# A change to a kernel

A Trainium2 kernel in raw Bass. Each change is traced through the code before it is run; then its result is given, and at the end why.

## The inputs

From the reference program:

~~~python
kernel_name = 'mk_conv_attn_hybrid_d2_conv_nchw96_2a633c'
~~~

The reference program's inputs, by name, type and shape:

~~~text
x: float32 [32, 96, 56, 56]
L0_conv_w1: float32 [576, 96, 1, 1]
L0_conv_g1: float32 [576]
L0_conv_b1: float32 [576]
L0_conv_w2: float32 [576, 1, 3, 3]
L0_conv_g2: float32 [576]
L0_conv_b2: float32 [576]
L0_conv_w3: float32 [96, 576, 1, 1]
L0_conv_g3: float32 [96]
L0_conv_b3: float32 [96]
L1_attn_w1: float32 [192, 96]
L1_attn_bn1_gamma: float32 [192]
L1_attn_bn1_beta: float32 [192]
L1_attn_bn1_mean: float32 [192]
L1_attn_bn1_var: float32 [192]
L1_attn_r: float32 [192, 192]
L1_attn_i: float32 [192, 192]
L1_attn_rb: float32 [192]
L1_attn_ib: float32 [192]
L1_attn_w2: float32 [96, 192]
L1_attn_bn2_gamma: float32 [96]
L1_attn_bn2_beta: float32 [96]
L1_attn_bn2_mean: float32 [96]
L1_attn_bn2_var: float32 [96]
L1_ffn_W1: float32 [384, 96]
L1_ffn_b1: float32 [384]
L1_ffn_W2: float32 [96, 384]
L1_ffn_b2: float32 [96]
~~~

## The kernel

This version passes the check below. Parts that the changes do not touch are left out, as marked.

~~~python
from contextlib import ExitStack
import numpy as np
import concourse.bass as bass
from concourse import mybir
ALU = mybir.AluOpType
ACT = mybir.ActivationFunctionType
AX = mybir.AxisListType
F32 = mybir.dt.float32
F16 = mybir.dt.float16
F8 = mybir.dt.float8e5
C = 96
PL = 576
GRP = 5
W = 56
TOK = W * W
PW = W + 2
ROWS = 8
CH = ROWS * W
NCH = TOK // CH
H = 192
HID = 384
MT = HID // 128
KH = W // 2 + 1
KP = 32
NJ = W // 2
TP = 2 * W
EPS = 1e-5
UN = PL // 64
SL = W // 2 + 1
# ... lines 30 to 37 stand in the diff
        return
    eng.wait_ge(sem, value)
def tables():
    n1, p2 = np.divmod(np.arange(TP), 2)
    k1 = np.arange(KH)
    t1 = np.zeros((TP, NJ, 2, 2, KP))
    t4 = np.zeros((2, 2, KP, NJ, W, 2))
    half = np.where((k1 == 0) | (k1 == KH - 1), 0.5, 1.0)[:, None]
    for j in range(NJ):
        for b in range(2):
            n = 56 * n1 + 2 * j + b
            th = 2 * np.pi * ((n[:, None] * k1[None]) % TOK) / TOK
            on = (p2 == b)[:, None]
            t1[:, j, b, 0, :KH] = np.cos(th) * on
            t1[:, j, b, 1, :KH] = -np.sin(th) * on
            n = 56 * np.arange(W) + 2 * j + b
            th = 2 * np.pi * ((k1[:, None] * n[None]) % TOK) / TOK
            t4[b, 0, :KH, j, :, b] = np.cos(th) * half
            t4[b, 1, :KH, j, :, b] = -np.sin(th) * half
    k2 = np.arange(W)
    n2 = 2 * np.arange(NJ)[None, :] + np.arange(2)[:, None]
    th = 2 * np.pi * ((n2[:, :, None] * k2) % W) / W
    co, si = np.cos(th) / W, np.sin(th) / W
    g2 = np.zeros((2, 2, NJ, 2, W))
    g2[:, 0, :, 0], g2[:, 0, :, 1] = co, -si
    g2[:, 1, :, 0], g2[:, 1, :, 1] = si, co
    g3 = np.zeros((2, W, 2, 2, NJ))
    ct, st = co.transpose(2, 0, 1), si.transpose(2, 0, 1)
# ... lines 66 to 78 left out
def build(nc, x4, cw1, g1, b1, cw2, g2, b2, cw3, g3, b3, aw1, bn1g, bn1b, bn1m, bn1v, ar, ai, arb, aib,
# ... lines 80 to 85 left out
    z2_d = nc.dram_tensor("z2_scratch", (NP, 4, 128, 9, 2 * QN), F32, kind="Internal").ap()
    z3_d = nc.dram_tensor("z3_scratch", (NB, C, TOK), F32, kind="Internal").ap()
    t_d = nc.dram_tensor("t_scratch", (NB, C, TOK), F32, kind="Internal").ap()
    a_d = nc.dram_tensor("a_scratch", (NB, 128, NJ, H), F32, kind="Internal").ap()
    c_d = nc.dram_tensor("c_scratch", (NB, KP, 4, NJ, C), F32, kind="Internal").ap()
    keep = ExitStack()
    with keep:
        def sb(name, shape, dt=F32, ctx=keep):
            return ctx.enter_context(nc.sbuf_tensor(name, shape, dt))
        def sem(name, ctx=keep):
            return ctx.enter_context(nc.semaphore(name))
# ... lines 97 to 103 left out
        fq1 = sb("fq1", [C, HID], F8)
        fq2 = sb("fq2", [128, MT, C], F8)
        fqb1 = sb("fqb1", [128, MT])
        fqb2 = sb("fqb2", [C, 1])
        epsc = sb("epsc", [128, 1])
        early = keep.enter_context(ExitStack())
        ident = sb("ident", [128, 128], ctx=early)
        ones = sb("ones", [C, 128], ctx=early)
        t1e = sb("t1e", [C, 640], ctx=early)
        w3T = sb("w3T", [128, GRP, C], ctx=early)
        w2t = sb("w2t", [128, UN, 9], ctx=early)
        lane = sb("lane", [128, 34], ctx=early)
        alpha = sb("alpha", [128, 3], ctx=early)
        bnp1 = sb("bnp1", [128, 2, UN], ctx=early)
        bnp = sb("bnp", [128, 2, GRP], ctx=early)
        bnp3 = sb("bnp3", [C, 2], ctx=early)
        s1 = sb("s1", [128, 2, UN], ctx=early)
        s1m = sb("s1m", [128, 2, 2, UN], ctx=early)
        s2 = sb("s2", [128, 2, GRP], ctx=early)
        def bn_finish(dve, link, mean, var, gamma, beta, al, out_s, out_b, tmp, s_var, s_std, base):
            link(nc.vector.tensor_scalar(tmp[0], var, al, al, ALU.mult, ALU.mult))
            nc.vector.tensor_scalar(tmp[0], tmp[0], EPS, None, ALU.add).then_inc(s_var, 1)
            dve.wait_ge(s_std, base + 1)
            link(nc.vector.reciprocal(tmp[1], tmp[0]))
            link(nc.vector.tensor_tensor(tmp[1], tmp[1], gamma, ALU.mult))
            link(nc.vector.tensor_scalar(out_s, tmp[1], al, None, ALU.mult))
            link(nc.vector.tensor_tensor(tmp[1], mean, out_s, ALU.mult))
# ... lines 131 to 139 stand in the diff
        ldx = [sem(f"conv_x_loaded{m}", pre) for m in range(2)]
        xhi_ready = sem("xhi_written", pre)
        xlo_ready = sem("xlo_written", pre)
# ... lines 143 to 158 stand in the diff
            flat = [sb(f"flat{k}", [C, n], ctx=st) for k, n in enumerate((PL, 9 * PL // C, PL))]
            flat_abs = sb("flat_abs", [C, PL], ctx=st)
            flat_m = sb("flat_m", [C, PL], ctx=st)
            rows = sb("rows", [C, 3], ctx=st)
            thr = sb("thr", [128, 3, 2], ctx=st)
            low = sb("low", [128, GRP * C], ctx=st)
            w3e = sb("w3e", [C, 640], ctx=st)
            w2n = sb("w2n", [128, UN, 9], ctx=st)
            aw1n = sb("aw1n", [C, 2, C + 1], ctx=st)
            abn = sb("abn", [C, 2, 4], ctx=st)
            abn2 = sb("abn2", [C, 4], ctx=st)
            aw2n = sb("aw2n", [C, 256], ctx=st)
            w2qt = sb("w2qt", [128, C], ctx=st)
            asc = sb("asc", [C, 3, 1], ctx=st)
            fw1n = sb("fw1n", [128, MT, C], ctx=st)
            fw2n = sb("fw2n", [C, HID], ctx=st)
            fbn = sb("fbn", [128, MT + 1], ctx=st)
            fb8 = sb("fb8", [128, MT + 1], F8, ctx=st)
            ps = [st.enter_context(nc.psum_tensor(f"sps{k}", [128, 512], F32)) for k in range(4)]
            s_ld = sem("setup_loads", st)
            s_sch = sem("setup_chain", st)
            s_rows = sem("rows_ready", st)
            s_tot = sem("totals_ready", st)
            s_svar = sem("setup_var", st)
            s_sstd = sem("setup_std", st)
            s_tin = sem("transpose_inputs", st)
            s_tout = sem("transposed", st)
# ... lines 186 to 190 left out
            for t in range(4):
                loads.append((w1n[:, t, :], cw1.rearrange("p c a b -> p (c a b)")[128 * t:128 * t + 128, :]))
                for k, v in enumerate((g2, b2)):
                    loads.append((bnp[:, k, t:t + 1], col(v)[128 * t:128 * t + 128, :]))
            for h in range(2):
                rows_h = slice(64 * h, 64 * h + 64)
                loads.append((w1n[rows_h, 4, :], cw1.rearrange("p c a b -> p (c a b)")[512:576, :]))
                for k, v in enumerate((g2, b2)):
                    loads.append((bnp[rows_h, k, 4:5], col(v)[512:576, :]))
                loads.append((aw1n[:, h, 0:C], aw1[C * h:C * h + C, :]))
                for k, v in enumerate((bn1g, bn1b, bn1m, bn1v)):
                    loads.append((abn[:, h, k:k + 1], col(v)[C * h:C * h + C, :]))
            for q in range(4):
                quad = slice(32 * q, 32 * q + 32)
                loads.append((w2n[quad, :, :], cw2.rearrange("(u g c) a h w -> g c u (a h w)", g=2, c=32)[q // 2]))
                for k, v in enumerate((g1, b1)):
# ... lines 207 to 213 left out
            for k, v in enumerate((bn2g, bn2b, bn2m, bn2v)):
# ... lines 215 to 217 left out
            for k, v in enumerate((ar, ai)):
# ... lines 219 to 222 left out
            for k, v in enumerate((arb, aib)):
# ... lines 224 to 232 left out
            turns = [(w1n[:, t, :], 128, C, t1e[:, 128 * t:128 * t + 128]) for t in range(GRP)]
# ... lines 234 to 238 left out
            def totals_tensor(pe, k):
                pe.wait_ge(s_rows, k + 1)
                bank, cols = (ps[0], rows[:, 0:1]) if k % 2 == 0 else (ps[1], rows[:, 1:3])
                nc.tensor.matmul(bank[:, 0:1 + k % 2], ones[:, :], cols, start=True, stop=True).then_inc(s_tot, 1)
            def turn_tensor(pe, n):
                src, p, f, dst = turns[n]
# ... lines 245 to 248 left out
                nc.tensor.transpose(ps[2 + n % 2][0:f, 0:p], src, ident[0:p, 0:p]).then_inc(s_tout, 1)
# ... lines 250 to 255 left out
            def setup_vector(dve):
# ... lines 257 to 270 left out
                for k, n in enumerate((C * PL, 9 * PL, C * PL)):
# ... lines 272 to 274 left out
                    nc.vector.tensor_reduce(rows[:, 0:1], flat_abs[:, 0:f], AX.X, ALU.add).then_inc(s_rows, 1)
# ... lines 276 to 279 left out
                    link(nc.vector.tensor_reduce(rows[:, 1:2], flat_m[:, 0:f], AX.X, ALU.add))
                    link(nc.vector.tensor_tensor(flat_m[:, 0:f], flat_m[:, 0:f], flat_abs[:, 0:f], ALU.mult))
                    nc.vector.tensor_reduce(rows[:, 2:3], flat_m[:, 0:f], AX.X, ALU.add).then_inc(s_rows, 1)
                    dve.wait_ge(s_tot, 2 * k + 2)
                    link(nc.vector.tensor_scalar(low[:, 0:1], ps[1][:, 0:1], 1.0, None, ALU.max))
                    link(nc.vector.reciprocal(low[:, 1:2], low[:, 0:1]))
                    link(nc.vector.tensor_tensor(alpha[:, k:k + 1], ps[1][:, 1:2], low[:, 1:2], ALU.mult))
                def ternary(dst, src, p, n, k):
                    link(nc.vector.tensor_scalar(low[0:p, 0:n], src, thr[0:p, k, 1:2], None, ALU.is_lt))
                    link(nc.vector.scalar_tensor_tensor(out=dst, in0=src, scalar=thr[0:p, k, 0:1], in1=low[0:p, 0:n],
                                                        op0=ALU.is_gt, op1=ALU.subtract))
# ... lines 291 to 293 left out
                ternary(w2t[:, :, :].rearrange("p t c -> p (t c)"), w2v, 128, UN * 9, 1)
# ... lines 295 to 297 left out
                for h in range(2):
# ... lines 299 to 304 left out
                    link(nc.vector.tensor_scalar(aw1n[:, h, 0:C], aw1n[:, h, 0:C], asc[:, 2, :], None, ALU.subtract))
                    link(nc.vector.tensor_tensor(asc[:, 2, :], m, asc[:, 1, :], ALU.mult))
                    link(nc.vector.tensor_tensor(aw1n[:, h, C:C + 1], b, asc[:, 2, :], ALU.subtract))
# ... lines 308 to 312 left out
                link(nc.vector.tensor_tensor(w2shift[:, :], b, asc[:, 2, :], ALU.subtract))
# ... lines 314 to 317 left out
                nc.vector.tensor_copy(low[0:1, 0:1], fbn[0:1, 0:1]).then_inc(s_tin, 1)
                for n, (src, p, f, dst) in enumerate(turns):
# ... lines 320 to 324 left out
                for q in range(2):
                    rows_q = slice(64 * q, 64 * q + 64)
# ... lines 327 to 332 left out
            t1d = sb("t1d", [C, 2 * UN, 2, 32], ctx=st)
            prod = sb("prod", [C, PL], ctx=st)
            prodd = sb("prodd", [C, 2 * UN, 2, 32], ctx=st)
            gtmp = [sb(f"gtmp{k}", [128, UN], ctx=st) for k in range(4)]
            tps = [st.enter_context(nc.psum_tensor(f"tps{k}", [TP, 4, 128], F32)) for k in range(2)]
            gps = [st.enter_context(nc.psum_tensor(f"gps{k}", [C, 512], F32)) for k in range(2)]
            yps = ps[0:2]
            ld = [sem(f"x_loaded{m}", st) for m in range(2)]
            turned = sem("x_turned", st)
            copied = sem("xT_copied", st)
            s_gacc = sem("gram_added", st)
            xt_used = sem("xT_used", st)
            s_ch = sem("gram_chain", st)
            s_init = sem("gram_init", st)
            s_y = sem("gy_done", st)
            s_prod = sem("prod_ready", st)
            s_q = sem("sums_done", st)
            s_var = sem("bn1_var", st)
            s_std = sem("bn1_std", st)
            block = st.enter_context(nc.Block())
            NG = NJ // 4
            @block.sync
            def _(sp):
                sp.dma_start(ident[:, :], ident_d).then_inc(s_ident, 16)
                for n in range(NB):
                    if n >= 2:
                        sp.wait_ge(turned, (n - 1) * NG)
                    sp.dma_start(xa[:, n % 2, :], x[n]).then_inc(ld[n % 2], 16)
                    if n >= 1:
                        for dst, src in loads[10 * n - 10:10 * n]:
                            sp.dma_start(dst, src, allow_slow_non_contiguous=True).then_inc(s_ld, 16)
# ... lines 364 to 369 stand in the diff
                        n = i * (2 * NG) + NG * m
                        if g < NG:
                            if g == 0:
                                pe.wait_ge(ld[m], i * 16 + 16)
                            wait_count(pe, copied, n + g - 1)
                            for k in range(4):
                                at = (4 * g + k) * TP
                                ins = nc.tensor.transpose(tps[g % 2][:, k, 0:C], xa[:, m, at:at + TP], ident[0:C, 0:C])
                            ins.then_inc(turned, 1)
                        if g >= 1:
                            pe.wait_ge(copied, n + g)
                            for k in range(4):
                                b = (g - 1) % 2
                                ins = nc.tensor.matmul(gps[m][:, 0:C + 1], xT[:, b, k, 0:C], xT[:, b, k, :],
                                                       start=(i == 0 and g == 1 and k == 0),
                                                       stop=(i == NP - 1 and g == NG and k == 3))
                            ins.then_inc(xt_used, 1)
                        setup_tensor(pe, (2 * i + m) * (NG + 1) + g)
            @block.tensor
            def _(pe):
                pe.wait_ge(s_ident, 16)
                for i in range(NP):
                    gram_tensor(pe, i)
                for step in range(NB * (NG + 1), 130 + len(turns)):
                    setup_tensor(pe, step)
                pe.wait_ge(s_gacc, 1)
                for k, (a, n) in enumerate(((0, 512), (512, 64))):
                    nc.tensor.matmul(yps[k][0:C, 0:n], gacc[:, 0:C], t1e[:, a:a + n], start=True, stop=True).then_inc(s_y, 1)
                pe.wait_ge(s_prod, 1)
                for u in range(UN):
# ... lines 400 to 402 left out
                    ins = nc.tensor.matmul(yps[0][:, UN + u:UN + u + 1], both, ones[:, 0:1], start=True, stop=True)
                ins.then_inc(s_q, 1)
            def gram_scalar(act, i):
                for m in range(2):
                    for g in range(NG):
# ... lines 408 to 410 left out
                        nc.scalar.activation(xT[:, g % 2, :, 0:C], tps[g % 2][:, :, 0:C], ACT.Copy).then_inc(copied, 1)
            @block.scalar
            def _(act):
                act.wait_ge(s_init, 1)
                for i in range(NP):
                    gram_scalar(act, i)
                    if i == min(5, NP - 1):
                        for k, v in enumerate((abn[:, :, 3:4], abn2[:, 3:4])):
                            act.wait_ge(s_svar, k + 1)
                            nc.scalar.activation(v, v, ACT.Sqrt).then_inc(s_sstd, 1)
                for c in range(NCH):
                    xhi_scalar(act, 0, 0, c)
                act.wait_ge(s_var, 1)
                nc.scalar.activation(gtmp[0][:, :], gtmp[0][:, :], ACT.Sqrt).then_inc(s_std, 1)
            @block.gpsimd
            def _(pool):
                for c in range(NCH):
                    xlo_pool(pool, 0, 0, c)
            @block.vector
            def _(dve):
                chain = [0]
                def link(ins):
                    chain[0] += 1
                    ins.then_inc(s_ch, 1)
                    dve.wait_ge(s_ch, chain[0])
                nc.vector.memset(xT[:, :, :, C:C + 1], 1.0).then_inc(s_init, 1)
                setup_vector(dve)
                for y in range(2):
                    link(nc.vector.tensor_copy(t1d[:, :, y, :], t1e[:, 0:PL].rearrange("p (q c) -> p q c", c=32)))
                tap_chain = [0]
                def tap_link(ins):
                    tap_chain[0] += 1
# ... lines 443 to 449 stand in the diff
                tap_link(nc.vector.tensor_scalar(wv[:, 0, 1, :, :], w[:, :, 0, :], odd, None, ALU.mult))
                tap_link(nc.vector.tensor_scalar(wv[:, 1, 0, :, :], w[:, :, 2, :], even, None, ALU.mult))
                tap_link(nc.vector.tensor_scalar(wv[:, 1, 1, :, :], w[:, :, 2, :], odd, None, ALU.mult))
                tap_link(nc.vector.scalar_tensor_tensor(out=wv[:, 0, 0, :, :], in0=w[:, :, 1, :], scalar=odd,
                                                    in1=wv[:, 0, 0, :, :], op0=ALU.mult, op1=ALU.add))
                tap_link(nc.vector.scalar_tensor_tensor(out=wv[:, 1, 1, :, :], in0=w[:, :, 1, :], scalar=even,
                                                    in1=wv[:, 1, 1, :, :], op0=ALU.mult, op1=ALU.add))
                one = lane[:, 0:32].unsqueeze(1).broadcast_to([128, UN * 3, 32])
                for da in range(2):
                    for y in range(2):
                        to = taps[:, :, da, :, y, :]
                        v = wv[:, da, y, :, :].unsqueeze(3).broadcast_to([128, UN, 3, 32])
                        nc.vector.tensor_tensor(to, one.rearrange("p (u x) c -> p u x c", u=UN), v,
                                                ALU.mult).then_inc(s_taps, 1)
                dve.wait_ge(xt_used, NB * NG)
                link(nc.vector.tensor_copy(gacc[:, :], gps[0][:, 0:C + 1]))
                nc.vector.tensor_tensor(gacc[:, :], gacc[:, :], gps[1][:, 0:C + 1], ALU.add).then_inc(s_gacc, 1)
                for k, (a, n) in enumerate(((0, 512), (512, 64))):
                    dve.wait_ge(s_y, k + 1)
                    link(nc.vector.tensor_tensor(prod[:, a:a + n], t1e[:, a:a + n], yps[k][0:C, 0:n], ALU.mult))
                v = prod[:, :].rearrange("p (q c) -> p q c", c=32)
                link(nc.vector.tensor_copy(prodd[:, :, 0, :], v))
                nc.vector.tensor_copy(prodd[:, :, 1, :], v).then_inc(s_prod, 1)
                dve.wait_ge(s_q, 1)
                mean, var = gtmp[2][:, :], gtmp[3][:, :]
                link(nc.vector.tensor_scalar(mean, yps[0][:, 0:UN], 1.0 / COUNT, None, ALU.mult))
                link(nc.vector.tensor_scalar(var, yps[0][:, UN:2 * UN], 1.0 / COUNT, None, ALU.mult))
                link(nc.vector.tensor_tensor(gtmp[0][:, :], mean, mean, ALU.mult))
                link(nc.vector.tensor_tensor(var, var, gtmp[0][:, :], ALU.subtract))
# ... lines 479 to 484 left out
        with st:
            hhi = sb("hhi", [128, 3, SL, PW], F16, ctx=st)
            hlo = sb("hlo", [128, 3, SL, PW], F16, ctx=st)
            z2 = sb("z2", [128, 3, 2, 2, QN], ctx=st)
            stats = sb("stats", [128, NP, 2 * UN, 24], ctx=st)
            mvs = sb("mvs", [128, 2, UN, 2, 2], ctx=st)
            mv = sb("mv", [128, UN, 2, 2], ctx=st)
            mvt = sb("mvt", [128, GRP, 2], ctx=st)
            gtmp = [sb(f"ctmp{k}", [128, GRP], ctx=st) for k in range(2)]
            c1 = st.enter_context(nc.psum_tensor("c1ps", [128, 4, 512], F32))
            dw = st.enter_context(nc.psum_tensor("dwps", [128, 2, 2, 512], F32))
            c1_full = sem("conv1_done", st)
            h_ready = sem("h32_written", st)
            hi_ready = sem("hi_written", st)
            lo_ready = sem("lo_written", st)
            dw_full = sem("depthwise_done", st)
            za_done = sem("z2_first_copied", st)
            zd_done = sem("z2_second_copied", st)
            s_stat = sem("z2_stats", st)
            stz = [sem(f"z2_stored{k}", st) for k in range(3)]
            s_settled = sem("conv_settled", st)
            s_ch = sem("conv_chain", st)
            s_aggr = sem("z2_stats_gathered", st)
            s_mix = sem("mix_in", st)
            s_mixed = sem("mix_done", st)
            s_var = sem("bn2_var", st)
            s_std = sem("bn2_std", st)
            block = st.enter_context(nc.Block())
            NV = 2 * UN
            NN = NP * NV
            def store_z2(sp, i, v):
                n = i * NV + v
                sp.wait_ge(za_done, n + 1)
                sp.wait_ge(zd_done, n + 1)
                m, u = v // UN, v % UN
                p, slot = (64 * m, 8) if u == UN - 1 else (64 * (u % 2), 4 * m + u // 2)
                for q in range(4):
                    dst = z2_d[i, q, p:p + 64, slot, :].rearrange("(g c) x -> c g x", g=2)
                    src = z2[32 * q:32 * q + 32, v % 3, :, :, :].rearrange("p g r x -> p g (r x)")
# ... lines 524 to 532 stand in the diff
                    elif before:
                        store_z2(sp, i - 1, NV + v - 2)
            @block.sync
            def _(sp):
                conv_sync(sp, 0, False, True)
                for i in range(1, NP - 1):
                    conv_sync(sp, i, True, True)
                conv_sync(sp, NP - 1, True, False)
                for v in (NV - 2, NV - 1):
# ... lines 542 to 567 stand in the diff
                pe.wait_ge(hi_ready, n + 1)
                pe.wait_ge(lo_ready, n + 1)
                for r in range(2):
                    wait_count(pe, (za_done, zd_done)[r], n)
                    pe.sem_inc(s_settled, 1)
                    k = 0
                    for part in (hhi, hlo):
                        for da in range(2):
                            for dx in range(3):
                                for g in range(2):
                                    half = slice(64 * g, 64 * g + 64)
                                    for j in range(2):
                                        a0 = QS * (2 * r + j) + da
                                        ins = nc.tensor.matmul(
                                            dw[64 * j:64 * j + 64, r, g, 0:QN],
                                            taps[half, u, da, dx, :, :].rearrange("p y c -> p (y c)"),
                                            part[half, s, a0:a0 + QS, dx:dx + W], start=(k == 0), stop=(k == 11))
                                k += 1
                    ins.then_inc(dw_full, 1)
            def conv_tensor(pe, i, before):
                for v in range(NV):
                    conv1_tensor(pe, i, v)
                    if v >= 2:
                        depthwise(pe, i, v - 2)
                    elif before:
                        depthwise(pe, i - 1, NV + v - 2)
# ... lines 594 to 599 stand in the diff
                for v in (NV - 2, NV - 1):
                    depthwise(pe, NP - 1, v)
                pe.wait_ge(s_mix, 1)
                for q in range(4):
                    o = c1[32 * q:32 * q + 32, 0, :]
                    n = UN // 2 + 1 - q // 2
                    nc.tensor.matmul(o[:, 0:2 * n], lane[:, 0:32], mv[:, q // 2::2, q % 2, :], start=True, stop=True)
                    if q >= 2:
                        ins = nc.tensor.matmul(o[:, 2 * n:2 * n + 2], lane[:, 0:32], mv[:, UN - 1, q % 2, :],
# ... lines 609 to 615 stand in the diff
                wait_count(act, stz[v % 3], (i * (NV // 3) + v // 3) * 64)
                wait_count(act, s_stat, (n - 2) * 4)
                nc.scalar.activation(z2[:, v % 3, :, 0, :], dw[:, 0, :, 0:QN], ACT.Copy).then_inc(za_done, 1)
            def conv_scalar(act, i, before, more):
                for v in range(NV):
# ... lines 621 to 634 stand in the diff
                    if split is not None:
                        xhi_scalar(act, *split)
                    if v >= 2:
                        copy_first(act, i, v - 2)
                    elif before:
                        copy_first(act, i - 1, NV + v - 2)
            @block.scalar
            def _(act):
                act.wait_ge(s_zero, 1)
                conv_scalar(act, 0, False, True)
                for i in range(1, NP - 1):
                    conv_scalar(act, i, True, True)
                conv_scalar(act, NP - 1, True, False)
                for v in (NV - 2, NV - 1):
                    copy_first(act, NP - 1, v)
                act.wait_ge(s_var, 1)
                nc.scalar.activation(gtmp[0][:, :], gtmp[0][:, :], ACT.Sqrt).then_inc(s_std, 1)
            def conv_pool(pool, i, more):
                for v in range(NV):
                    n = i * NV + v
                    split = split_of(i, v, more)
                    if split is not None:
                        xlo_pool(pool, *split)
                    pool.wait_ge(hi_ready, n + 1)
                    wait_count(pool, dw_full, (n - 2) * 2)
                    to, h, hi = (q[:, v % 3, :, :].rearrange("p a b -> p (a b)") for q in (hlo, h32, hhi))
                    nc.gpsimd.tensor_tensor(to, h, hi, ALU.subtract).then_inc(lo_ready, 1)
            @block.gpsimd
# ... lines 663 to 667 left out
            def take_stats(dve, i, v, r):
                dve.wait_ge((za_done, zd_done)[r], i * NV + v + 1)
                for g in range(2):
                    at = 12 * g + 6 * r
                    nc.vector.bn_stats(stats[:, i, v, at:at + 6], z2[:, v % 3, g, r, :]).then_inc(s_stat, 1)
            def copy_second(dve, i, v):
                dve.wait_ge(dw_full, (i * NV + v) * 2 + 2)
                wait_count(dve, stz[v % 3], (i * (NV // 3) + v // 3) * 64)
                nc.vector.tensor_copy(z2[:, v % 3, :, 1, :], dw[:, 1, :, 0:QN]).then_inc(zd_done, 1)
            LAST = 3
            EARLY = NP - LAST
            gathered = [(u, g) for u in range(UN) for g in range(2)]
            def gather_early(dve, u, g):
                dve.wait_ge(s_stat, EARLY * NV * 4)
                nc.vector.bn_aggr(mvs[:, 0, u, g, :], stats[:, 0:EARLY, u:u + UN + 1:UN, 12 * g:12 * g + 12]
                                  ).then_inc(s_aggr, 1)
            def gather_late(dve, u, g):
                dve.wait_ge(s_stat, (NN - UN + u + 1) * 4)
                nc.vector.bn_aggr(mvs[:, 1, u, g, :], stats[:, EARLY:NP, u:u + UN + 1:UN, 12 * g:12 * g + 12]
                                  ).then_inc(s_aggr, 1)
            def gather(dve, i, v):
# ... lines 689 to 692 left out
                u = v - UN - 3
# ... lines 694 to 696 left out
            def conv_vector(dve, i, before):
                for v in range(NV):
                    n = i * NV + v
                    late = (i, v - 2) if v >= 2 else (i - 1, NV + v - 2) if before else None
                    if late is not None:
                        take_stats(dve, *late, 0)
                    dve.wait_ge(h_ready, n * 3 + 3)
                    wait_count(dve, dw_full, (n - 2) * 2)
                    to, h = (q[:, v % 3, :, :].rearrange("p a b -> p (a b)") for q in (hhi, h32))
                    nc.vector.tensor_copy(to, h).then_inc(hi_ready, 1)
                    if late is not None:
# ... lines 708 to 711 left out
            def _(dve):
# ... lines 713 to 724 left out
                for u in range(NV - UN - 3, UN):
                    for g in range(2):
                        gather_late(dve, u, g)
                dve.wait_ge(s_aggr, 4 * UN)
                sq = wv[:, :, :, :, :].rearrange("p a b u x -> p (a b u x)")[:, 0:4 * UN]
# ... lines 730 to 736 left out
                link(nc.vector.tensor_scalar(mvt[:, :, :].rearrange("p t k -> p (t k)"), c1[:, 0, 0:2 * GRP], 0.25 * LAST / NP,
                                             None, ALU.mult))
                link(nc.vector.tensor_tensor(gtmp[0][:, :], mvt[:, :, 0], mvt[:, :, 0], ALU.mult))
                link(nc.vector.tensor_tensor(gtmp[0][:, :], mvt[:, :, 1], gtmp[0][:, :], ALU.subtract))
# ... lines 741 to 743 left out
        pre.close()
        st = ExitStack()
        with st:
            QC = TOK // 4
            z2m = sb("z2m", [128, 4, 9, QC], ctx=st)
            hl = sb("h2_split", [128, 2, 2, 2, 2, QC], F16, ctx=st)
            w3h = sb("w3h", [128, 2, C], F16, ctx=st)
# ... lines 751 to 768 left out
            def load_quarter(sp, i, q):
                for m, slots in enumerate((slice(0, 4), slice(4, 9))):
                    sp.dma_start(z2m[:, q, slots, :], z2_d[i, q, :, slots, :]).then_inc(ldm[q][m], 16)
            def store_half(sp, i, h):
                sp.wait_ge(z3_ready, (i * 2 + h + 1) * 8)
                for m in range(2):
                    to = z3_d[2 * i + m].rearrange("c (a h x) -> h c a x", a=2, h=2)[h]
                    sp.dma_start(to, z3[:, h, m, :, :]).then_inc(stz[h], 16)
# ... lines 777 to 794 left out
            def project_scalar(act, i):
                for q in range(4):
                    for m in range(2):
                        act.wait_ge(ldm[q][m], i * 16 + 16)
                        for t in (2, 3, 0, 1):
                            v = z2m[:, q, 4 * m + t, :]
                            nc.scalar.activation(v, v, ACT.Relu, bias=s2[:, 1, t:t + 1], scale=s2[:, 0, t:t + 1]
                                                 ).then_inc(h2_ready, 1)
                    v = z2m[:, q, 8, :]
                    nc.scalar.activation(v, v, ACT.Relu, bias=s2[:, 1, 4:5], scale=s2[:, 0, 4:5]).then_inc(h2_ready, 1)
# ... lines 805 to 810 left out
            def split_views(n, m):
                h32 = z2m[:, n % 4, 4 * m + 2:4 * m + 4, :].rearrange("p t x -> p (t x)")
                hi, lo = (hl[:, n % 2, k, m, :, :].rearrange("p t x -> p (t x)") for k in range(2))
                return h32, hi, lo
            @block.gpsimd
            def _(pool):
                for n in range(4 * NP):
                    for m in range(2):
                        pool.wait_ge(hi_ready, 2 * n + m + 1)
                        wait_count(pool, p_full, 4 * n - 4)
                        h32, hi, lo = split_views(n, m)
                        nc.gpsimd.tensor_tensor(lo, h32, hi, ALU.subtract).then_inc(lo_ready, 1)
            def project_tensor(pe, i):
                for c in range(NQ):
                    n, first = i * 4 + c // 2, c % 2 == 0
                    cols = slice(c % 2 * QN, c % 2 * QN + QN)
                    banks = [pps[(2 * c + m) % 8][:, 0:QN] for m in range(2)]
                    for m in range(2):
# ... lines 829 to 831 left out
                        for t in range(2):
                            nc.tensor.matmul(banks[m], w3T[:, t, :], z2m[:, c // 2, 4 * m + t, cols],
# ... lines 834 to 836 left out
                    for m in range(2):
                        half = slice(64 * m, 64 * m + 64)
                        nc.tensor.matmul(banks[m], w3T[half, 4, :], z2m[half, c // 2, 8, cols], start=False, stop=False)
                    for m in range(2):
# ... lines 841 to 843 left out
                        for t in range(2):
                            for k in range(2):
                                ins = nc.tensor.matmul(banks[m], w3h[:, t, :], hl[:, n % 2, k, m, t, cols],
# ... lines 847 to 853 left out
            def split_vector(dve, n, m):
                dve.wait_ge(h2_ready, n * 9 + 4 * m + 2)
                wait_count(dve, p_full, 4 * n - 4)
                h32, hi, lo = split_views(n, m)
                nc.vector.tensor_copy(hi, h32).then_inc(hi_ready, 1)
            def project_vector(dve, i):
                for c in range(NQ):
# ... lines 861 to 863 left out
                    for m in range(2):
# ... lines 865 to 869 left out
                        to = z3[:, h, m, c % 2, :].rearrange("p (a b) -> p a b", b=W)[:, o:o + 2 * QS - 1:2, :]
                        nc.vector.tensor_copy(to, bank[:, 0:QN].rearrange("p (a b) -> p a b", b=W)
                                              ).then_inc(z3_ready, 1)
                        nc.vector.bn_stats(stats[:, i, m, c * 6:c * 6 + 6], bank[:, 0:QN]).then_inc(s_stat, 1)
# ... lines 874 to 896 left out
PLACES = {'load_in': (0, 143, 286, 429, 571, 714, 863),
# ... lines 898 to 952 left out
def tokens_stage(nc, st, NB, x, out, z3_d, t_d, a_d, c_d, t1_d, t4_d, g2_d, g3_d, mean_w, s3, w1a, w2p, w2q, w2shift,
                 diag, fq1, fq2, fqb1, fqb2, epsc):
    def sb(name, shape, dt=F32):
        return st.enter_context(nc.sbuf_tensor(name, shape, dt))
    def sem(name):
        return st.enter_context(nc.semaphore(name))
# ... lines 959 to 964 left out
    xin = sb("x_tok", [C, 3, CH])
    y = sb("y", [C + 1, 2, NJ, W, 2])
# ... lines 967 to 973 left out
    sp_t = sb("s_plus", [128, 2, 2, 8, W])
    dm_t = sb("d_minus", [128, 2, 2, 8, W])
    im_t = sb("imag_scaled", [128, 2, 8, W])
# ... lines 977 to 987 left out
    h16 = sb("h16", [128, 2, MT, CH], F16)
    hq = sb("hq", [128, 2, MT, CH], F8)
    o16 = sb("o16", [C, 4, CH], F16)
    onat = sb("onat", [C, W, W])
    WB, SB, X, CB, OB, L0, L1 = [
        st.enter_context(nc.psum_tensor(f"bank_{k}", [128, n, 512], F32))
# ... lines 994 to 1000 left out
        sem(k) for k in ("ln1_squared", "ln1_sums", "ln1_mean2", "ln1_var", "ln1_var_max", "ln1_std", "ln1_row"))
    w1_full, rt_done, h_done, s1_full, a_done = (
        sem(k) for k in ("w1_done", "rstd_tokens", "h_done", "stage1_done", "a_copied"))
# ... lines 1004 to 1006 left out
        sem(k) for k in ("spectrum", "spectrum_scaled", "sum_real", "diff_real", "sum_imag", "diff_imag", "relu_plus",
                         "z_done"))
# ... lines 1009 to 1013 left out
        sem(k) for k in ("ln2_squared", "ln2_sums", "ln2_mean", "ln2_mean2", "ln2_var", "ln2_var_max", "ln2_std",
                         "ln2_rstd"))
    bm_full, xc_done, br_full, yq_done = (sem(k) for k in ("mean_spread", "centred", "rstd_spread", "normed"))
    f1_full, h16_done, hb_done, hq_done, f2_full, o_done, ob_done, out_done, st_out = (
        sem(k) for k in ("mlp1_done", "mlp1_copied", "mlp1_biased", "mlp1_quantised", "mlp2_done", "mlp2_copied",
                         "mlp2_biased", "out_done", "out_stored"))
# ... lines 1020 to 1023 left out
    at = PLACES
    def here(s, name, live):
        return [(at[name].index(s + NT * lag), lag) for lag in range(len(live))
                if live[lag] and s + NT * lag in at[name]]
# ... lines 1028 to 1042 left out
    def load_in(sp, n, c):
        wait_count(sp, y_done, n * NCH + max(c - 2, 0))
        cols = slice(c * CH, c * CH + CH)
        sp.dma_start(zin[:, c % 3, :], z3_d[n, :, cols]).then_inc(ld_in[c % 3], 16)
        sp.dma_start(xin[:, c % 3, :], x[n, :, cols]).then_inc(ld_in[c % 3], 16)
    def load_row(sp, f, par, r):
# ... lines 1049 to 1051 left out
        for q, c in enumerate(cs):
            row = y[C:C + 1, par, 4 * c:4 * c + 4, :, :].rearrange("p j a b -> p (j a b)")
            sp.dma_start(row, va[32 * q:32 * q + 1, :]).then_inc(ld_row, 16)
    def load_b(sp, f, k):
# ... lines 1056 to 1061 left out
        src = a_d[f, 4 * k0:4 * (k0 + n)].rearrange("(k q) j c -> (q j) k c", q=4)
        sp.dma_start(bt[:, k0:k0 + n, :], src).then_inc(ld_b[k], 16)
    def store_c(sp, m, k):
        sp.wait_ge(c_done, m * 8 + 2 * k + 2)
        to = c_d[m, 8 * k:8 * k + 8].rearrange("k q j c -> (q j) k c")
        sp.dma_start(to, cc[:, k % 2, :, :]).then_inc(st_c[k % 2], 16)
    def load_d(sp, m, k):
# ... lines 1069 to 1071 left out
        src = c_d[m, 8 * k:8 * k + 8].rearrange("k q j c -> (k q) j c")
        sp.dma_start(d[32 * k:32 * k + 32, :, :], src).then_inc(ld_d, 16)
    def load_t(sp, b, c):
# ... lines 1075 to 1077 left out
        cols = slice(c * CH, c * CH + CH)
        sp.dma_start(tb[:, cols], t_d[b, :, cols]).then_inc(ld_t if c < NCH - 1 else ld_t6, 16)
# ... lines 1080 to 1118 left out
    def mean1_tensor(pe, f, par, r):
# ... lines 1120 to 1123 left out
        for q, c in enumerate(chunks_of(r)):
            rows = y[0:C, par, 4 * c:4 * c + 4, :, :].rearrange("p j a b -> p (j a b)")
            nc.tensor.matmul(L0[32 * q:32 * q + 32, 0, 0:CH], mean_w[:, 0:32], rows, start=True, stop=True)
    def square1_tensor(pe, f, r):
        pe.wait_ge(sq1_done, f * 2 + r + 1)
        for q, c in enumerate(chunks_of(r)):
            ins = nc.tensor.matmul(L1[32 * q:32 * q + 32, 0, 0:CH], mean_w[:, 0:32], sq[:, q, :], start=True, stop=True)
        ins.then_inc(sum1_full, 1)
    def mean2_tensor(pe, b, r):
# ... lines 1133 to 1140 left out
        for q, c in enumerate(chunks_of(r)):
            nc.tensor.matmul(L0[32 * q:32 * q + 32, 0, 0:CH], mean_w[:, 0:32], tb[:, c * CH:c * CH + CH],
                             start=True, stop=True)
    def square2_tensor(pe, b, r):
        pe.wait_ge(sq2_done, b * 2 + r + 1)
        for q, c in enumerate(chunks_of(r)):
            ins = nc.tensor.matmul(L1[32 * q:32 * q + 32, 0, 0:CH], mean_w[:, 0:32], sq[:, q, :], start=True, stop=True)
        ins.then_inc(sum2_full, 1)
    def spread_tensor(pe, b, p, rows, full):
        for c in pair_of(p):
            r, q = c // 4, c % 4
            ins = nc.tensor.matmul(LL[c % 2][0:C, 0, 0:CH], row1[32 * q:32 * q + 1, :], rows[32 * q:32 * q + 1, r, :],
# ... lines 1153 to 1195 left out
    def w2_tensor(pe, m, u):
        pe.wait_ge(z_done, m * 12 + 2 * (2, 2, 3, 3, 5, 5, 6, 6)[u])
        wait_count(pe, c_done, m * 8 + u)
        for j, k1 in enumerate(ks_of(u)):
# ... lines 1200 to 1279 left out
    def scaled_scalar(act, m, g):
        wide, k0, n = XG[g]
        re = xs[:, 0:n, 0:W]
# ... lines 1283 to 1288 left out
        nc.scalar.activation(im_t[:, g % 2, 0:n, :], xs[:, 0:n, W:TP], ACT.Copy,
                             scale=diag[:, wide, 0:1]).then_inc(ace_done, 1)
    def relu_scalar(act, m, g):
# ... lines 1292 to 1295 left out
        nc.scalar.activation(v, v, ACT.Relu).then_inc(r_done, 1)
    def h16_scalar(act, b, k):
# ... lines 1298 to 1301 left out
        nc.scalar.activation(h16[:, c % 2, q, :], LL[k % 2][:, 0, 0:CH], ACT.Copy).then_inc(h16_done, 1)
    def o16_scalar(act, b, c):
        act.wait_ge(f2_full, b * NCH + c + 1)
        wait_count(act, out_done, b * NCH + c - min(c, 3))
        nc.scalar.activation(o16[:, c % 4, :], OB[0:C, 0, 0:CH], ACT.Copy).then_inc(o_done, 1)
# ... lines 1307 to 1314 left out
    def squares1_scalar(act, f, par, r):
# ... lines 1316 to 1320 left out
        rows = y[0:C, par, 4 * cs[0]:4 * cs[-1] + 4, :, :].rearrange("p j a b -> p (j a b)")
        to = sq[:, 0:len(cs), :].rearrange("p q c -> p (q c)")
        nc.scalar.activation(to, rows, ACT.Square).then_inc(sq1_done, 1)
    def squares2_scalar(act, b, r):
# ... lines 1325 to 1332 left out
        to = sq[:, 0:len(cs), :].rearrange("p q c -> p (q c)")
        nc.scalar.activation(to, tb[:, cs[0] * CH:(cs[-1] + 1) * CH], ACT.Square).then_inc(sq2_done, 1)
# ... lines 1335 to 1339 left out
    def mean2_scalar(act, b, r):
# ... lines 1341 to 1343 left out
        nc.scalar.activation(mrow[0:w, r, :], L0[0:w, 0, 0:CH], ACT.Copy).then_inc(mr_done, 1)
        wait_count(act, var2_done, b * 2 + r)
        nc.scalar.activation(m2b[0:w, :], L0[0:w, 0, 0:CH], ACT.Square).then_inc(m2_done, 1)
    def a_scalar(act, f, par, g):
# ... lines 1348 to 1355 left out
        nc.scalar.activation(a[:, (par + p) % 2, k:k + 2, :],
                             SB[:, 0, 0:2 * H].rearrange("p (b c) -> p b c", b=2), ACT.Copy).then_inc(a_done, 1)
    def h_scalar(act, f, g):
        act.wait_ge(rt_done, f * NG + g + 1)
        wait_count(act, s1_full, f * NG + g - 1)
        for e in range(2):
            nc.scalar.activation(h[:, g % 2, e * H:e * H + H], WB[0:TP, 0, e * (H + 1):e * (H + 1) + H], ACT.Relu,
                                 scale=rt[:, g % 2, e, :]).then_inc(h_done, 1)
    def bn3_scalar(act, n, c):
        k, per = c % 3, 3 if c % 3 == 0 else 2
# ... lines 1366 to 1399 left out
    def prep_pool(pool, n, par, c):
# ... lines 1401 to 1404 left out
        to = y[0:C, par, :, ROWS * c:ROWS * c + ROWS, :].rearrange("p j a b -> p a j b")
        v, xv = (q[:, c % 3, :].rearrange("p (a j b) -> p a j b", a=ROWS, b=2) for q in (zin, xin))
        nc.gpsimd.tensor_tensor(to, v, xv, ALU.add).then_inc(y_done, 1)
    def imag_pool(pool, m, g):
# ... lines 1409 to 1413 left out
        nc.gpsimd.tensor_tensor(v, v, im, ALU.subtract).then_inc(sd_done, 1)
    def out_pool(pool, b, c):
# ... lines 1416 to 1418 left out
        to = onat[:, :, 8 * c:8 * c + 8].rearrange("p a (j b) -> p j a b", b=2)
        v, o = (q.rearrange("p (j a b) -> p j a b", j=4, b=2) for q in (tb[:, c * CH:c * CH + CH], o16[:, c % 4, :]))
        nc.gpsimd.tensor_tensor(to, v, o, ALU.add).then_inc(out_done, 1)
# ... lines 1422 to 1432 left out
    def real_vector(dve, m, g):
# ... lines 1434 to 1436 left out
        im = xs[:, 0:n, W:TP]
# ... lines 1438 to 1442 left out
    def fold_vector(dve, m, g):
# ... lines 1444 to 1448 left out
        to = zq if wide else zp[:, k0 // 8 % 2, :, :]
        for k, op in ((0, ALU.add), (1, ALU.subtract)):
            nc.vector.scalar_tensor_tensor(out=to[:, 0:n, W * k:W * k + W], in0=dm_t[:, g % 2, k, 0:n, :], scalar=0.0,
                                           in1=sp_t[:, g % 2, k, 0:n, :], op0=ALU.max, op1=op).then_inc(z_done, 1)
    def var_vector(dve, v, m2, w, var_done, max_done, count):
        nc.vector.tensor_tensor(v, L1[0:w, 0, 0:CH], m2[0:w, :], ALU.subtract).then_inc(var_done, 1)
# ... lines 1455 to 1477 left out
    def centre_vector(dve, b, c):
        dve.wait_ge(bm_full, b * NCH + c + 1)
        wait_count(dve, yq_done, b * NCH + c - 1)
        nc.vector.tensor_tensor(xc[:, c % 2, :], tb[:, c * CH:c * CH + CH], LL[c % 2][0:C, 0, 0:CH],
                                ALU.subtract).then_inc(xc_done, 1)
# ... lines 1483 to 1582 left out
~~~

## The check

Each version is built for the chip and then run in the instruction-level simulator with its race detector on. The run must end, and the outputs must be finite and agree with the reference within bounds. A version can fail by a data race, a semaphore race, a deadlock, NaN or inf, wrong values, a read of memory that it has not written, or a refusal by the build. The simulator fills memory that was never written with NaN and refuses most reads of bytes that still belong to an earlier tile. The race detector takes semaphore waits and drains, with what follows from them, as order. Queue order serves between TensorE's matmuls and transposes, except in the row-tile case below; on another engine it does not order a compute instruction's write after an earlier compute instruction's read, whatever the distance. It also counts as data races, when nothing orders them, two engines on one PSUM bank and 32-partition quadrant, reads included; two matmuls from different row tiles of one tiling mode into one bank and quadrant; and two Pool instructions in which different Q7 cores both read or both write the same 16 partitions, the cores being counted from each operand's start partition. A wait on an engine's compute instruction covers its earlier compute instructions. Most reads of SBUF or PSUM bytes last written under another tensor's name are refused, padding included.

## Change 1, to the kernel above

~~~diff
--- before.py
+++ after.py
@@ -30,8 +30,6 @@
 QS = 7
 QN = QS * W
 NQ = TOK // QN
-CS = 9
-CN = CS * W
 NP4 = NJ // 4
 def wait_count(eng, sem, value):
     if isinstance(value, int) and value <= 0:
@@ -131,9 +129,11 @@
             link(nc.vector.tensor_tensor(out_b, beta, tmp[1], ALU.subtract))
         pre = keep.enter_context(ExitStack())
         xin = sb("xin", [C, 2, TOK], ctx=pre)
-        xhi = sb("xhi", [C, 2, W, W], F16, ctx=pre)
-        xlo = sb("xlo", [C, 2, W, W], F16, ctx=pre)
-        t1h = sb("t1h", [C, PL], F16, ctx=pre)
+        xa16 = sb("x_packed", [128, 2, W + 1, W], F16, ctx=pre)
+        xl16 = sb("x_low_rest", [128, 2, W + 1, W], F16, ctx=pre)
+        xlo = sb("xlo", [C, 2, W + 1, W], F16, ctx=pre)
+        t1h = sb("t1h", [128, PL], F16, ctx=pre)
+        t1l = sb("t1l", [128, PL], F16, ctx=pre)
         h32 = sb("h32", [128, 3, SL, PW], ctx=pre)
         wv = sb("wv", [128, 2, 2, UN, 3], ctx=pre)
         taps = sb("taps", [128, UN, 2, 3, 2, 32], F16, ctx=pre)
@@ -143,16 +143,30 @@
         s_zero = sem("borders_zero", pre)
         s_taps = sem("taps_ready", pre)
         s_wv = sem("tap_chain", pre)
+        s_t1 = sem("t1_copied", pre)
+        lo_placed = [sem(f"x_low_placed{m}", pre) for m in range(2)]
         def xhi_scalar(act, j, m, c):
             if c == 0:
                 act.wait_ge(ldx[m], j * 16 + 16)
-            to = xhi[:, m, ROWS * c:ROWS * c + ROWS, :].rearrange("p a b -> p (a b)")
+            to = xa16[0:C, m, ROWS * c:ROWS * c + ROWS, :].rearrange("p a b -> p (a b)")
             nc.scalar.activation(to, xin[:, m, c * CH:c * CH + CH], ACT.Copy).then_inc(xhi_ready, 1)
+            if c == NCH - 1:
+                nc.scalar.activation(xa16[0:C, m, W, :], xin[:, m, 0:W], ACT.Copy).then_inc(xhi_ready, 1)
         def xlo_pool(pool, j, m, c):
-            pool.wait_ge(xhi_ready, (2 * j + m) * NCH + c + 1)
+            at = (2 * j + m) * (NCH + 1) + c + 1
+            pool.wait_ge(xhi_ready, at)
             rows = slice(ROWS * c, ROWS * c + ROWS)
-            to, hi = (q[:, m, rows, :].rearrange("p a b -> p (a b)") for q in (xlo, xhi))
+            to, hi = (q[0:C, m, rows, :].rearrange("p a b -> p (a b)") for q in (xlo, xa16))
             nc.gpsimd.tensor_tensor(to, xin[:, m, c * CH:c * CH + CH], hi, ALU.subtract).then_inc(xlo_ready, 1)
+            if c == NCH - 1:
+                pool.wait_ge(xhi_ready, at + 1)
+                nc.gpsimd.tensor_tensor(xlo[:, m, W, :], xin[:, m, 0:W], xa16[0:C, m, W, :], ALU.subtract
+                                        ).then_inc(xlo_ready, 1)
+        def place_low(sp, j, m):
+            sp.wait_ge(xlo_ready, (2 * j + m + 1) * (NCH + 1))
+            sp.dma_start(xa16[C:128, m, :, :], xlo[0:128 - C, m, :, :]).then_inc(lo_placed[m], 16)
+            sp.dma_start(xl16[0:64, m, 0:W // 2 + 1, :], xlo[32:C, m, 0:W // 2 + 1, :]).then_inc(lo_placed[m], 16)
+            sp.dma_start(xl16[64:128, m, W // 2 + 1:W + 1, :], xlo[32:C, m, W // 2 + 1:W + 1, :]).then_inc(lo_placed[m], 16)
         st = ExitStack()
         with st:
             w1n = sb("w1n", [128, GRP, C], ctx=st)
@@ -364,6 +378,11 @@
                 for m in range(2):
                     sp.dma_start(xin[:, m, :], x[m]).then_inc(ldx[m], 16)
                 sp.wait_ge(s_ld, ALL)
+                sp.wait_ge(s_taps, 1)
+                sp.dma_start(t1h[C:128, :], t1h[0:128 - C, :]).then_inc(s_t1, 16)
+                for half in (slice(0, 64), slice(64, 128)):
+                    sp.dma_start(t1l[half, :], t1h[32:C, :]).then_inc(s_t1, 16)
+                place_low(sp, 0, 0)
             def gram_tensor(pe, i):
                 for m in range(2):
                     for g in range(NG + 1):
@@ -443,7 +462,7 @@
                     ins.then_inc(s_wv, 1)
                     dve.wait_ge(s_wv, tap_chain[0])
                 nc.vector.memset(h32[:, :, :, :], 0.0).then_inc(s_zero, 1)
-                nc.vector.tensor_copy(t1h[:, :], t1e[:, 0:PL]).then_inc(s_taps, 1)
+                nc.vector.tensor_copy(t1h[0:C, :], t1e[:, 0:PL]).then_inc(s_taps, 1)
                 w = w2t[:, :, :].rearrange("p u (y x) -> p u y x", y=3)
                 even, odd = lane[:, 32:33], lane[:, 33:34]
                 tap_link(nc.vector.tensor_scalar(wv[:, 0, 0, :, :], w[:, :, 0, :], even, None, ALU.mult))
@@ -524,9 +543,13 @@
                     sp.dma_start(dst, src).then_inc(stz[v % 3], 16)
             def conv_sync(sp, i, before, more):
                 for v in range(NV):
+                    if v == 7:
+                        place_low(sp, i, 1)
+                    if more and v == 16:
+                        place_low(sp, i + 1, 0)
                     if more and v in (1, 8):
                         m = v // 8
-                        sp.wait_ge(xlo_ready, (2 * i + m + 1) * NCH)
+                        sp.wait_ge(xlo_ready, (2 * i + m + 1) * (NCH + 1))
                         sp.dma_start(xin[:, m, :], x[2 * i + 2 + m]).then_inc(ldx[m], 16)
                     if v >= 2:
                         store_z2(sp, i, v - 2)
@@ -542,26 +565,25 @@
                     store_z2(sp, NP - 1, v)
                 for k in range(3):
                     sp.wait_ge(stz[k], 64 * NN // 3)
+            def conv1_part(u, m, k, low):
+                half = slice(64 * (k // 2), 64 * (k // 2) + 64) if low else slice(0, 128)
+                x16, w16 = (xl16, t1l) if low else (xa16, t1h)
+                for q in range(4):
+                    r0, at = 1 + 2 * QS * k + q % 2, 64 * u + 32 * (q // 2)
+                    ins = nc.tensor.matmul(c1[32 * q:32 * q + 32, k, 0:QN], w16[half, at:at + 32],
+                                           x16[half, m, r0:r0 + 2 * QS - 1:2, :], start=not low, stop=low)
+                return ins
             def conv1_tensor(pe, i, v):
                 n = i * NV + v
                 m, u = v // UN, v % UN
                 if u == 0:
-                    pe.wait_ge(xlo_ready, (2 * i + m + 1) * NCH)
+                    pe.wait_ge(lo_placed[m], (i + 1) * 48)
                 wait_count(pe, h_ready, n * 3)
                 for k in range(4):
-                    for part in (xhi, xlo):
-                        for q in range(4):
-                            g, y = q // 2, q % 2
-                            if k < 3:
-                                r0 = 1 + 2 * CS * k + y
-                                rows = slice(r0, r0 + 2 * CS - 1, 2)
-                            else:
-                                rows = slice(1 - y, W - y, W - 2)
-                            cols = CN if k < 3 else 2 * W
-                            ins = nc.tensor.matmul(c1[32 * q:32 * q + 32, k, 0:cols],
-                                                   t1h[:, 64 * u + 32 * g:64 * u + 32 * g + 32], part[:, m, rows, :],
-                                                   start=(part is xhi), stop=(part is xlo))
-                    ins.then_inc(c1_full, 1)
+                    conv1_part(u, m, k, False)
+                for k in (0, 2, 1):
+                    conv1_part(u, m, k, True)
+                conv1_part(u, m, 3, True).then_inc(c1_full, 1)
             def depthwise(pe, i, v):
                 n = i * NV + v
                 s, u = v % 3, v % UN
@@ -594,6 +616,7 @@
             @block.tensor
             def _(pe):
                 pe.wait_ge(s_taps, 5)
+                pe.wait_ge(s_t1, 48)
                 conv_tensor(pe, 0, False)
                 for i in range(1, NP):
                     conv_tensor(pe, i, True)
@@ -609,7 +632,7 @@
                                                start=True, stop=True)
                 ins.then_inc(s_mixed, 1)
             def split_of(i, v, more):
-                return (i, 1, v - 1) if 1 <= v <= NCH else (i + 1, 0, v - 10) if more and 10 <= v < 10 + NCH else None
+                return (i, 1, v) if v < NCH else (i + 1, 0, v - UN) if more and UN <= v < UN + NCH else None
             def copy_first(act, i, v):
                 n = i * NV + v
                 act.wait_ge(dw_full, 2 * n + 1)
@@ -621,14 +644,15 @@
                     s, u = v % 3, v % UN
                     n = i * NV + v
                     wait_count(act, lo_ready, n - 2)
-                    act.wait_ge(c1_full, n * 4 + 3)
-                    src = c1[:, 0:3, 0:CN].rearrange("p k (a b) -> p k a b", b=W)
-                    to = h32[:, s, 1:1 + 3 * CS, 1:1 + W].rearrange("p (k a) b -> p k a b", k=3)
+                    act.wait_ge(c1_full, n + 1)
+                    src = c1[:, :, 0:QN].rearrange("p k (a b) -> p k a b", b=W)
+                    to = h32[:, s, 1:SL, 1:1 + W].rearrange("p (k a) b -> p k a b", k=4)
                     nc.scalar.activation(to, src, ACT.Relu, bias=s1[:, 1, u:u + 1], scale=s1[:, 0, u:u + 1]
                                          ).then_inc(h_ready, 1)
-                    act.wait_ge(c1_full, n * 4 + 4)
                     for e in range(2):
-                        nc.scalar.activation(h32[:, s, (SL - 1) * e, 1:1 + W], c1[:, 3, W * e:W * e + W], ACT.Relu,
+                        if e == 1:
+                            act.wait_ge(h_ready, n * 3 + 1)
+                        nc.scalar.activation(h32[:, s, (SL - 1) * e, 1:1 + W], c1[:, 3, QN - W:QN], ACT.Relu,
                                              bias=s1m[:, e, 1, u:u + 1], scale=s1m[:, e, 0, u:u + 1]
                                              ).then_inc(h_ready, 1)
                     split = split_of(i, v, more)
~~~

### Trace

1. Hunks in order.
- H1: `CS` and `CN` go.
- H2: `xhi` becomes `xa16` [128,2,57,56]; new `xl16` and `t1l`; `xlo` gains row 56; `t1h` grows to 128 partitions.
- H3: semaphores `s_t1`, `lo_placed[m]`; `xhi_ready` and `xlo_ready` count 8 per image; `place_low` issues three DMAs.
- H4: SP copies `t1h` into `t1h[96:128]` and `t1l`, then `place_low(sp, 0, 0)`.
- H5: the DVE copy targets `t1h[0:C]`.
- H6: `place_low` at v=7 and v=16; the `xlo_ready` wait is rescaled.
- H7: `conv1_part`, banks 0 to 3 of `c1`, one `c1_full` per unit.
- H8: PE waits `s_t1` 48.
- H9: `split_of` shifts one step earlier.
- H10: new `h32` activations.

2. Space. xa16, xl16 and xlo are each 2·57·56·2 = 12768 bytes per partition; the old pair took 25088. Growth is 38304 − 25088 + 1152 (`t1l`) = 14368 bytes. The allocations in lines 97 to 103 and 327 to 332 are left out, so no total can be formed.

3. Counts. Each image gives 7 + 1 = 8 increments. In `xlo_pool`, image 0, c=6 has at=7, and the extra op waits 8. Image 1, c=0 has at=9. `place_low(j,m)` waits (2j+m+1)·8, all chunks. It adds 48 to `lo_placed[m]` per pair, matching `(i + 1) * 48`. Three DMAs give `s_t1` 48. `h_ready` stays 3 per unit; `c1_full` is 1 per unit against `n + 1`. The counts agree.

4. Contraction. The high pass contracts hi channels 0 to 95 with `t1h[0:96]` and lo channels 0 to 31 with `t1h[96:128]`, a copy of `t1h[0:32]`. The low pass contracts lo channels 32 to 95 with `t1l[half]`, a copy of `t1h[32:96]`. Every term appears once. SP waits `s_taps` 1, and the `t1h` copy is the first printed increment of it.

5. Rows. r0 = 1+14k+y, seven rows at step 2. k=0 reads rows 1 to 14, k=1 reads 15 to 28, and `xl16[0:64]` holds rows 0 to 28. k=2 reads 29 to 42, k=3 reads 43 to 56, and `xl16[64:128]` holds 29 to 56. All reads land on written bytes. Row 56 of `xa16` is written by ACT on partitions 0 to 95 and by DMA on 96 to 127.

6. Values in `h32`. Slot s (1 to 28) holds row 2s−1+y, as before. The last seven-row block in bank 3, columns 336 to 391, is row 55 for y=0 and row 56 (a copy of row 0) for y=1. Slot 0 needs row 0 at y=1, slot 28 needs row 55 at y=0; the other parity is padding. The old `slice(1 - y, W - y, W - 2)` supplied the same useful rows. The definition of `s1m` is left out. The rewrite of slot 28 follows `act.wait_ge(h_ready, n * 3 + 1)`, which orders the two writes.

7. PSUM flags. Each bank and quadrant gets one `start=True` matmul, then one accumulating matmul on the same 392 columns. The Trainium skill, page "PSUM — Partial Sum Buffer", says a first matmul clears bits only in its own bank and quadrants, so the later starts in other banks do no harm. `wait_count(pe, h_ready, n * 3)` holds the overwrite until ACT has read the previous unit.

8. Row tiles. The low matmuls use row tile 0 for banks 0 and 1 and row tile 64 for banks 2 and 3, so no bank takes both 64-row tiles. High and low matmuls into one bank and quadrant differ in size, 128 rows against 64. For banks 2 and 3 the start row differs too (0 against 64). The stated rule covers row tiles of one tiling mode, which these are not. The single `c1_full` increment on the last matmul covers the earlier ones, since that page states matmuls complete in program order. The mixed sizes stay a residual doubt.

9. Is `xa16[0:C, 0]` overwritten while PE reads it? ACT at (i, v=9) writes chunk 0 of image (i+1, 0) after `c1_full` ≥ n+1, so unit 9 is done and the last m=0 unit, 8, with it. For m=1, ACT at (i, v=0) waits for unit 18i, which follows unit (i−1, 17). Earlier Pool reads of these bytes precede `xlo_ready`, which SP awaits before loading `xin`, and ACT waits on that load through `ldx`. The DMA writes of `place_low` follow `xlo_ready`, hence `xhi_ready`, hence the same `c1_full`. Closed by `act.wait_ge(c1_full, n + 1)`.

10. Does Pool overwrite `xlo[:, m]` while the previous `place_low` DMAs read it? PE waited `lo_placed[m]` before the first unit of that image; ACT's later `c1_full` wait inherits it, and Pool waits on `xhi_ready`. The chain holds. The same chain puts new `lo_placed[m]` increments after PE's wait, so no semaphore race.

11. Deadlock, SP against ACT. SP at (i, v=7) needs image (i,1) split, done by ACT and Pool at v=0 to 6. ACT at (i, 0) needs `ldx[1]` for pair i, issued by SP at (i−1, 8), or in setup for i=0. `copy_first` for units up to 4 needs stores of units up to 1, issued by SP at v ≤ 3. At v=8 SP waits the same 16(i+1) count, already met. SP at v=16 needs ACT's split through v=15, and the `copy_first` calls before it need stores up to unit 9, issued by v=11; `ldx[0]` for pair i+1 was issued at v=1. SP at v=1 waits (2i+1)·8, met before the pair began. No cycle with ACT.

12. Deadlock, PE and Pool. PE at v=9 waits for the DMAs from SP's v=7, which does not depend on unit 9. PE at (i+1, 0) waits for SP's (i, 16). Pool at v=15 runs `xlo_pool` before its `hi_ready` wait, and its v=14 step needs `dw_full` of unit 11, issued by PE at v=13. SP's stores before v=16 need depthwise of unit 13, issued by PE at v=15. All precede PE's wait. In setup, `place_low(sp, 0, 0)` needs ACT's image 0 chunks, which depend on loads SP already issued.

13. Pool operands. All three operands of both Pool ops start at partition 0 and span 96 partitions, so the cores keep their own partitions. The extra op writes row 56, disjoint from chunk 6, and reads `xin` before SP's reload, which waits for the eighth increment. DMA dtypes match, and moving operands are 392 columns, under 512.

14. Weighing. No fault follows from the printed lines. The riskiest new access is the `place_low` write into `xa16[C:128]` and `xl16` against PE's reads of the previous image, closed through `act.wait_ge(c1_full, n + 1)` and `sp.wait_ge(xlo_ready, ...)`. The open doubts are the 128-row and 64-row matmuls sharing a bank, and the unformed SBUF total. The forecast is a pass.

Verdict before the run: it passes the check (chance of passing: 66 in 100).

### Result

The version passed the check. It also gave the right result on a Trainium2 chip.

## Why change 1 passed

A near version failed with a data race:

~~~text
PsumBankConflict: PSUM bank conflict (core 0): PE WRITE(c1ps) and the earlier PE WRITE(c1ps) both use PSUM bank 1, partitions 0-31, and nothing orders them: the earlier instruction is PE instruction #1843 and engine PE is only synchronized with PE instructions through #1838. PSUM collision: two Tensor Engine matmuls from different row tiles (stationary operands at SBUF partitions 64 and 0, tiling mode 64x32) write the same PSUM bank quadrant (partitions 0-31 and 0-31) without ordering. The PE array runs different row tiles of one tiling mode concurrently; on trn2 this is NRT error 1004 (PSUM_COLLISION) at 4 or more fp32 columns per matmul and silently wrong sums at 1-2 columns.
[cut]
~~~

From that version to this one (the hunks that bear on the fault; 5 others are left out):

~~~diff
--- before.py
+++ after.py
@@ -562,10 +566,12 @@
                 for k in range(3):
                     sp.wait_ge(stz[k], 64 * NN // 3)
-            HI_TOP, HI_END, LOW = 0, 1, 2
-            WALK = ((0, HI_TOP, 3, 0, 2), (1, HI_END, 1, 0, CS), (0, HI_TOP, 0, 0, CS), (1, HI_END, 2, 0, CS),
-                    (0, HI_TOP, 1, 0, CS), (1, HI_END, 0, 0, CS), (0, HI_TOP, 2, 0, CS), (1, LOW, 1, LS, CS),
-                    (0, LOW, 0, 0, CS), (1, LOW, 2, 0, CS), (0, LOW, 1, 0, LS), (1, HI_END, 3, 0, 2),
-                    (1, LOW, 3, 0, 2))
-            OPENS = {3: 0, 1: 1, 0: 2, 2: 3}
+            def conv1_part(u, m, k, low):
+                half = slice(64 * (k // 2), 64 * (k // 2) + 64) if low else slice(0, 128)
+                x16, w16 = (xl16, t1l) if low else (xa16, t1h)
+                for q in range(4):
+                    r0, at = 1 + 2 * QS * k + q % 2, 64 * u + 32 * (q // 2)
+                    ins = nc.tensor.matmul(c1[32 * q:32 * q + 32, k, 0:QN], w16[half, at:at + 32],
+                                           x16[half, m, r0:r0 + 2 * QS - 1:2, :], start=not low, stop=low)
+                return ins
             def conv1_tensor(pe, i, v):
                 n = i * NV + v
@@ -574,19 +580,9 @@
                     pe.wait_ge(lo_placed[m], (i + 1) * 48)
                 wait_count(pe, h_ready, n * 3)
-                for at, (side, part, k, a, b) in enumerate(WALK):
-                    half = slice(64 * side, 64 * side + 64)
-                    x16, w16 = (xl16, t1l) if part == LOW else (xa16, t1h)
-                    for q in range(4):
-                        g, y = q // 2, q % 2
-                        if k < 3:
-                            r0 = 1 + 2 * CS * k + y + 2 * a
-                            rows = slice(r0, r0 + 2 * (b - a) - 1, 2)
-                        else:
-                            rows = slice(1 - y, W - y, W - 2)
-                        ins = nc.tensor.matmul(c1[32 * q:32 * q + 32, k, a * W:b * W],
-                                               w16[half, 64 * u + 32 * g:64 * u + 32 * g + 32], x16[half, m, rows, :],
-                                               start=(OPENS[k] == at), stop=(part == LOW))
-                    if (k, a, part) in ((1, 0, LOW), (3, 0, LOW)):
-                        ins.then_inc(c1_full, 1)
+                for k in range(4):
+                    conv1_part(u, m, k, False)
+                for k in (0, 2, 1):
+                    conv1_part(u, m, k, True)
+                conv1_part(u, m, 3, True).then_inc(c1_full, 1)
             def depthwise(pe, i, v):
                 n = i * NV + v
~~~

The fragile place is the low pass, whose 64-row matmuls run on two row tiles. `half = slice(64 * (k // 2), 64 * (k // 2) + 64) if low else slice(0, 128)` ties tile 0 to banks 0 and 1 and tile 64 to banks 2 and 3, and the high pass uses all 128 rows. Seven rows per bank allow this: banks 0 and 1 read rows 1 to 28, banks 2 and 3 read rows 29 to 56, matching the halves of `xl16`.

The rule stands in the message and in the Trainium skill, page "PSUM — Partial Sum Buffer": matmuls from different row tiles of one tiling mode must not write one bank and quadrant unordered.

The near version ran every `conv1_tensor` matmul 64 rows deep. `WALK` sent `(1, HI_END, 1, 0, CS)` and later `(0, HI_TOP, 1, 0, CS)` into bank 1 with no wait between. These are likely the reported pair: partitions 64 and 0, `q` 0, #1843 following the four matmuls of the first entry after #1838. That version on a chip: not run.

For a 128-row and a 64-row matmul sharing a bank the page gives no measurement; the evidence is this version's right result on the chip.

The trace in hindsight. Step 8 decided it: no bank takes both 64-row tiles, the very fault of the near version. Step 14 ranked the `place_low` writes as riskiest and left only the mixed 128-row and 64-row matmuls and the space as doubts.

Step 6 is false in "The last seven-row block in bank 3, columns 336 to 391": those 56 columns hold one row, the seventh; rows 55 and 56 as given are right. Its "as before" also fails for slot 28 at y=1, where the old `slice(1 - y, W - y, W - 2)` gave row 54, not row 56; the step itself counts that parity as padding.

Step 2 (space), step 4 (first `s_taps` increment) and step 6 (`s1m`) rested on left-out lines. The build settles the space. The mixed 128-row and 64-row matmuls were not flagged and gave the right result on the chip.

To carry over. When a contraction is split over 64-row tiles of the PE array, list for each PSUM bank and quadrant the start partition and size of every matmul that writes it; two row tiles of one tiling mode need separate banks or quadrants, or a wait or an explicit drain between them, since queue order does not separate them.
